# A change to a kernel

A Trainium2 kernel in Tile for eight cores. Each change is traced through the code before it is run; then its result is given, and at the end why.

## The inputs

From the reference program:

~~~python
kernel_name = 'mk_seq_preln_d2_jaxref_r4_515e0a'
~~~

The reference program's inputs, by name, type and shape, before any split over the cores:

~~~text
L0_attn_x: bfloat16 [4, 1024, 256]
L0_attn_W_in: bfloat16 [256, 1024]
L0_attn_W_A: bfloat16 [512, 16]
L0_attn_W_B: bfloat16 [512, 16]
L0_attn_W_C: bfloat16 [512, 16]
L0_attn_W_out: bfloat16 [512, 256]
L0_attn_norm_w: bfloat16 [512]
L0_ffn_gate_w: bfloat16 [8, 256]
L0_ffn_gate_b: bfloat16 [8]
L0_ffn_w1: bfloat16 [8, 256, 512]
L0_ffn_b1: bfloat16 [8, 512]
L0_ffn_w2: bfloat16 [8, 512, 256]
L0_ffn_b2: bfloat16 [8, 256]
L1_attn_W_qkv: bfloat16 [768, 256]
L1_attn_W_o: bfloat16 [256, 256]
L1_ffn_Wr: bfloat16 [256, 16]
L1_ffn_Wg: bfloat16 [16, 256, 128]
L1_ffn_Wu: bfloat16 [16, 256, 128]
L1_ffn_Wd: bfloat16 [16, 128, 256]
L1_ffn_Sg: bfloat16 [256, 256]
L1_ffn_Su: bfloat16 [256, 256]
L1_ffn_Sd: bfloat16 [256, 256]
~~~

## The kernel

This version passes the check below. Lines that stand in the diff are not repeated here, as marked.

~~~python
from contextlib import ExitStack
import numpy as np
from concourse import mybir, bass
from concourse.replica_groups import get_hbm_peer
F32, BF, FP, I32 = mybir.dt.float32, mybir.dt.bfloat16, mybir.dt.float16, mybir.dt.int32
A = mybir.AluOpType
AF = mybir.ActivationFunctionType
AX = mybir.AxisListType
GROUPS = [list(range(8))]
def input_shard_spec():
    return {"L0_attn_x": (("core_a", "core_b"), None, None)}
def _tables():
    p = np.arange(128)
    rope = np.zeros((2, 128, 512), np.float32)
    inv = 10000.0 ** (np.arange(0, 16, 2) / 16.0)
    for h in range(2):
        pos = np.concatenate([(2 * j + h) * 128 + np.arange(128) for j in range(4)])
        ang = pos[None, :] / inv[:, None]
        r = p % 32
        for q in range(128):
            d = r[q] % 16
            if r[q] < 16:
                rope[h, q] = np.cos(ang[d // 2])
            else:
                rope[h, q] = np.sin(ang[d // 2]) * (-1.0 if d % 2 == 0 else 1.0)
    sel = np.zeros((2, 128, 2, 4, 8), np.float32)
    bias = np.full((2, 128, 8), -1e4, np.float32)
    for h in range(2):
        own = lambda i: 2 * i + h
        oth = lambda i: 2 * i + 1 - h
        for q in range(128):
            g = q // 32
            for o, src in ((0, own(g)), (1, oth(g))):
                for j in range(4):
                    if src < own(j):
                        bias[h, q, o * 4 + j] = 0.0
                        for i in range(4):
                            sel[h, q, o, j, i] = float(src < own(i) < own(j))
# ... lines 39 to 45 stand in the diff
    mC[0:32, :64] = 0
    mB[0:32, :64] = 0
    mC[32:64, 64:] = 0
    mB[32:64, 64:] = 0
    mC[64:96, 64:] = 0
# ... lines 51 to 62 stand in the diff
def kernel(tc, ins, outs):
    nc = tc.nc
    v, s, g, te, sy = nc.vector, nc.scalar, nc.gpsimd, nc.tensor, nc.sync
    out = outs[0]
    percore_np, shared_np = _tables()
    d_percore = nc.inline_tensor(percore_np, name="percore")
    d_shared = nc.inline_tensor(shared_np, name="sharedtab")
    NPC, NSH = percore_np.shape[2], shared_np.shape[1]
    with tc.sbuf_pool(name="const", bufs=1) as cp, \
            tc.tile_pool(name="work", bufs=2) as wp, ExitStack() as es, ExitStack() as ep_, ExitStack() as top:
        pp = fpool = None
        def psphase(name):
            nonlocal pp
            ep_.pop_all().close()
            pp = ep_.enter_context(tc.tile_pool(name="ps_" + name, bufs=2, space=bass.MemoryType.PSUM, reuse_waits="tile"))
        def phase(name):
            nonlocal fpool
# ... lines 80 to 112 stand in the diff
        sy.dma_start(out=gb[:], in_=ins["L0_ffn_gate_b"].rearrange("(o e) -> o e", o=1))
        b2 = cp.tile([8, 256], BF, name="b2")
        sy.dma_start(out=b2[:], in_=ins["L0_ffn_b2"][:, :])
        w1 = cp.tile([128, 8, 2, 512], BF, name="w1")
# ... lines 117 to 126 stand in the diff
        wg = cp.tile([128, 18, 2, 128], BF, name="wg")
        wu = cp.tile([128, 18, 2, 128], BF, name="wu")
        wd = cp.tile([128, 18, 256], BF, name="wd")
        for n, t in (("g", wg), ("u", wu)):
            for e in range(0, 16, 8):
                sy.dma_start(out=t[:, e:e + 8], in_=ins["L1_ffn_W" + n][e:e + 8].rearrange("e (k p) m -> p e k m", p=128))
            for k in range(2):
                sy.dma_start(out=t[:, 16:18, k, :],
# ... lines 135 to 230 stand in the diff
            for k in range(2):
                te.matmul(pa[:], w_in[:, k, c * 128:(c + 1) * 128], xT[:, k], start=(k == 0), stop=(k == 1))
            for k in range(2):
                te.matmul(pz[:], w_in[:, k, 512 + c * 128:512 + (c + 1) * 128], xT[:, k], start=(k == 0), stop=(k == 1))
            ta = wp.tile([128, 512], FP, name="ta", tag="ta")
            tz = wp.tile([128, 512], FP, name="tz", tag="tz")
            s.activation(out=ta[:], in_=pa[:], func=AF.Tanh, scale=0.5)
            s.activation(out=tz[:], in_=pz[:], func=AF.Tanh, scale=0.5)
            u = wp.tile([128, 512], F32, name="u", tag="u")
            v.scalar_tensor_tensor(out=u[:], in0=ta[:], scalar=1.0, in1=pa[:], op0=A.add, op1=A.mult)
            v.scalar_tensor_tensor(out=xi[:, c], in0=tz[:], scalar=1.0, in1=u[:], op0=A.add, op1=A.mult)
        pA, pB, pC = psbig(), psbig(), psbig()
        for i, p in enumerate((pA, pB, pC)):
            for c in range(4):
                te.matmul(p[:], wrep[:, i, c].rearrange("p a b -> p (a b)"), xi[:, c], start=(c == 0), stop=(c == 3))
        xt = fpool.tile([128, 4, 512], FP, name="xt")
        for j in range(4):
            t = pstr()
            for c in range(4):
                te.transpose(t[:, c * 128:(c + 1) * 128], xi[:, c, j * 128:(j + 1) * 128], idh[:])
            (s.copy if j % 2 else v.tensor_copy)(out=xt[:, j], in_=t[:])
        ea = fpool.tile([128, 512], F32, name="ea")
        v.tensor_scalar(out=ea[:], in0=pA[:], scalar1=0.25, scalar2=0.0, op0=A.mult, op1=A.min)
        v.tensor_scalar(out=ea[:], in0=ea[:], scalar1=-5.0, scalar2=None, op0=A.max)
# ... lines 255 to 261 stand in the diff
        D = fpool.tile([128, 4, 128], F32, name="D")
        v.tensor_tensor(out=D[:], in0=L[:], in1=bc(R[:], 2, 128), op=A.subtract)
        dC = fpool.tile([128, 4, 128], F32, name="dC")
        dB = fpool.tile([128, 4, 128], F32, name="dB")
        mCb = bc(mC.rearrange("p (o t) -> p o t", o=1), 1, 4)
        mBb = bc(mB.rearrange("p (o t) -> p o t", o=1), 1, 4)
        v.scalar_tensor_tensor(out=dC[:], in0=D[:], scalar=40.0, in1=mCb, op0=A.min, op1=A.add)
        v.scalar_tensor_tensor(out=dB[:], in0=D[:], scalar=-40.0, in1=mBb, op0=A.max, op1=A.add)
        E0 = fpool.tile([128, 4, 128], F32, name="E0")
        s.activation(out=dC[:], in_=dC[:], func=AF.Exp)
        s.activation(out=dB[:], in_=dB[:], func=AF.Exp, scale=-1.0)
        s.activation(out=E0[:], in_=L[:], func=AF.Exp)
        r4 = lambda p: p[:].rearrange("p (j t) -> p j t", j=4)
        v.tensor_tensor(out=dC[:], in0=dC[:], in1=r4(pC), op=A.mult)
        v.tensor_tensor(out=dB[:], in0=dB[:], in1=r4(pB), op=A.mult)
        v.tensor_tensor(out=E0[:], in0=E0[:], in1=r4(pC), op=A.mult)
        bps = psbig()
        bend = fpool.tile([128, 4, 32], FP, name="bend")
        for j in range(4):
            te.transpose(bps[:, j * 32:(j + 1) * 32], dB[96:128, j, :], identf[96:128, 96:128])
        v.tensor_copy(out=bend[:], in_=bps[:, 0:128].rearrange("p (j n) -> p j n", j=4))
        sps = psbig()
        for j in range(4):
            te.matmul(sps[32 * j:32 * j + 32, :], bend[:, j], xt[:, j], start=True, stop=True, tile_position=(0, 32 * j))
        xs = fpool.tile([128, 520], FP, name="xs")
        v.tensor_copy(out=xs[:, 0:512], in_=sps[:])
# ... lines 288 to 295 stand in the diff
        M = fpool.tile([128, 4, 128], FP, name="M")
        v.tensor_tensor(out=M[:], in0=r4(mps), in1=bc(causT.rearrange("p (o t) -> p o t", o=1), 1, 4), op=A.mult)
        T8 = fpool.tile([128, 1, 8], F32, name="T8")
        v.tensor_copy(out=T8[:, 0, 0:4], in_=L[:, :, 127])
        v.tensor_tensor(out=T8[:, 0, 4:8], in0=xr[:, 512:516], in1=xr[:, 516:520], op=A.add)
        W = fpool.tile([128, 8, 1], F32, name="W")
        Wt = fpool.tile([128, 8, 8], F32, name="Wt")
        v.tensor_tensor(out=Wt[:], in0=sel, in1=bc(T8[:], 1, 8), op=A.mult)
        v.tensor_reduce(out=W[:, :, 0], in_=Wt[:], axis=AX.X, op=A.add)
        v.tensor_tensor(out=W[:, :, 0], in0=W[:, :, 0], in1=wbias, op=A.add)
        s.activation(out=W[:], in_=W[:], func=AF.Exp)
        G = fpool.tile([128, 2, 4, 128], FP, name="G")
        for o in range(2):
            v.tensor_tensor(out=G[:, o], in0=E0[:], in1=bc(W[:, 4 * o:4 * o + 4], 2, 128), op=A.mult)
        yT = fpool.tile([128, 4, 512], FP, name="yT")
        ysq = fpool.tile([128, 4, 512], BF, name="ysq")
        for c in range(4):
            yp = psbig()
            cs = slice(c * 128, (c + 1) * 128)
            for j in range(4):
                te.matmul(yp[:, j * 128:(j + 1) * 128], xt[:, j, cs], M[:, j], start=(j == 0), stop=False, skip_group_check=True)
            for j in range(4):
                te.matmul(yp[:, j * 128:(j + 1) * 128], xs[:, cs], G[:, 0, j], start=False, stop=False, skip_group_check=True)
                te.matmul(yp[:, j * 128:(j + 1) * 128], xr[:, cs], G[:, 1, j], start=False, stop=(j == 3), skip_group_check=True)
            v.tensor_copy(out=yT[:, c], in_=yp[:])
            s.activation(out=ysq[:, c], in_=yp[:], func=AF.Square)
        ssp = psbig()
        for j in range(4):
            for c in range(4):
                te.matmul(ssp[:, j:j + 1], ysq[:, c, j * 128:(j + 1) * 128], onesb[:, 0:1], start=(c == 0), stop=(c == 3))
        ms = wp.tile([128, 4], F32, name="ms", tag="ms")
        v.tensor_scalar(out=ms[:], in0=ssp[:, 0:4], scalar1=1.0 / 512, scalar2=4096.0 * float(np.finfo(np.float32).eps),
                        op0=A.mult, op1=A.add)
        rms = wp.tile([128, 4], F32, name="rms", tag="rms")
        g.tensor_tensor(out=rms[:], in0=ms[:], in1=mhalf[:], op=A.pow)
        for j in range(4):
            op = psbig()
# ... lines 333 to 492 stand in the diff
~~~

## The check

Each version is built for the chip and then run in the instruction-level simulator with its race detector on. The run must end, and the outputs must be finite and agree with the reference within bounds. A version can fail by a data race, a semaphore race, a deadlock, NaN or inf, wrong values, a read of memory that it has not written, or a refusal by the build. The simulator fills memory that was never written with NaN and refuses most reads of bytes that still belong to an earlier tile. Tile gives a tile its slot at its first write; tiles of one tag take their slots in the order in which the code first writes them, while other ready work may be reordered; a deadlock over slots is found when the kernel is built.

## Change 1, to the kernel above

~~~diff
--- before.py
+++ after.py
@@ -39,7 +39,9 @@
                             sel[h, q, o, j, 4 + i] = float(src < oth(i) < own(j))
     hb = np.zeros((2, 128, 1), np.float32)
     hb[0] = -1e30
-    percore = np.concatenate([rope, sel.reshape(2, 128, 64), bias, hb], axis=2)
+    hm = np.zeros((2, 128, 1), np.float32)
+    hm[1] = 1.0
+    percore = np.concatenate([sel.reshape(2, 128, 64), bias, hb, hm, rope], axis=2)
     t = np.arange(128)
     mC = np.full((128, 128), -1e4, np.float32)
     mB = np.full((128, 128), 1e4, np.float32)
@@ -51,12 +53,8 @@
     mB[64:96, :64] = 0
     mB[96:128, :] = 0
     causal_T = (t[:, None] <= t[None, :]).astype(np.float32)
-    reset = np.ones((128, 512), np.float32)
-    reset[:, ::128] = 0
-    shared = np.concatenate([mC, mB, causal_T, reset], axis=1)
-    diag = np.where(t[None, :] <= t[:, None], 0.0, -1e30).astype(np.float32)
     ident = np.eye(128, dtype=np.float32)
-    shared = np.concatenate([shared, diag, ident], axis=1)
+    shared = np.concatenate([ident, mC, mB, causal_T], axis=1)
     return percore.astype(np.float32), shared.astype(np.float32)
 class K:
     pass
@@ -80,33 +78,35 @@
             psphase(name)
             es.pop_all().close()
             fpool = es.enter_context(tc.tile_pool(name="sb_" + name, bufs=1, reuse_waits="tile"))
-        def swap(cc, dst, src, sem):
+        def swap(dst, src, sem):
             for arm in tc.SwitchCoreId([mybir.EngineType.Pool], n=128):
                 peer = get_hbm_peer(arm.pa)
                 cc.remote_dma(dst, src, remote_sem=sem, pid=peer.peer_pid, routing_id=peer.peer_routing_id,
                               dma_engine_mask=peer.peer_dma_mask)
+        KV = 4 * 256 + 2 * 272
         xr = cp.tile([128, 520], FP, name="xr")
-        kv_r = cp.tile([128, 12, 256], FP, name="kv_r")
-        every = cp.tile([128, 8, 4, 256], BF, name="every")
-        cc = top.enter_context(tc.collective(replica_groups=GROUPS, shared_outs=[xr[:], kv_r[:], every[:]], sems=3))
+        kv_r = [cp.tile([128, KV], FP, name="kv_r%d" % i) for i in range(2)]
+        every = [cp.tile([128, 8, 2, 256], BF, name="every%d" % i) for i in range(2)]
+        cc = top.enter_context(tc.collective(replica_groups=GROUPS, sems=5,
+                                             shared_outs=[xr[:]] + [t[:] for t in kv_r + every]))
         phase("a")
         h = sy.partition_id() % 2
-        x0b = fpool.tile([128, 4, 256], BF, name="x0b")
+        x0b = cp.tile([128, 4, 256], BF, name="x0b")
         xv = ins["L0_attn_x"].rearrange("b (j h p) d -> (b h) p j d", h=2, p=128)
         sy.dma_start(out=x0b[:], in_=xv[bass.ds(h, 1), :, :, :].rearrange("o p j d -> p (o j) d"))
+        sh = cp.tile([128, NSH], F32, name="sh")
+        s.dma_start(out=sh[:], in_=d_shared[:, :])
+        w_in = fpool.tile([128, 2, 1024], BF, name="w_in")
+        sy.dma_start(out=w_in[:], in_=ins["L0_attn_W_in"].rearrange("(k p) m -> p k m", p=128))
+        wabc = fpool.tile([128, 3, 4, 16], BF, name="wabc")
+        for i, n in enumerate("ABC"):
+            (s if i == 1 else sy).dma_start(out=wabc[:, i], in_=ins["L0_attn_W_" + n].rearrange("(c p) n -> p c n", p=128))
         pc = cp.tile([128, NPC], F32, name="pc")
         sy.dma_start(out=pc[:], in_=d_percore[bass.ds(h, 1), :, :].rearrange("o p f -> p (o f)"))
-        sh = cp.tile([128, NSH], F32, name="sh")
-        s.dma_start(out=sh[:], in_=d_shared[:, :])
-        w_in = cp.tile([128, 2, 1024], BF, name="w_in")
-        s.dma_start(out=w_in[:], in_=ins["L0_attn_W_in"].rearrange("(k p) m -> p k m", p=128))
-        wabc = cp.tile([128, 3, 4, 16], BF, name="wabc")
-        for i, n in enumerate("ABC"):
-            sy.dma_start(out=wabc[:, i], in_=ins["L0_attn_W_" + n].rearrange("(c p) n -> p c n", p=128))
-        w_out = cp.tile([128, 4, 256], BF, name="w_out")
-        sy.dma_start(out=w_out[:], in_=ins["L0_attn_W_out"].rearrange("(c p) n -> p c n", p=128))
         rows = cp.tile([52, 128], BF, name="rows")
         sy.dma_start(out=rows[0:4, :], in_=ins["L0_attn_norm_w"].rearrange("(c p) -> c p", p=128))
+        w_out = fpool.tile([128, 4, 256], BF, name="w_out")
+        sy.dma_start(out=w_out[:], in_=ins["L0_attn_W_out"].rearrange("(c p) n -> p c n", p=128))
         sy.dma_start(out=rows[4:36, :], in_=ins["L0_ffn_b1"].rearrange("e (c p) -> (e c) p", p=128))
         sy.dma_start(out=rows[36:52, :], in_=ins["L0_ffn_gate_w"].rearrange("e (c p) -> (e c) p", p=128))
         gb = cp.tile([1, 8], BF, name="gb")
@@ -117,10 +117,10 @@
         w2 = cp.tile([128, 8, 4, 256], BF, name="w2")
         for e in range(0, 8, 2):
             sy.dma_start(out=w1[:, e:e + 2], in_=ins["L0_ffn_w1"][e:e + 2].rearrange("e (k p) m -> p e k m", p=128))
-            s.dma_start(out=w2[:, e:e + 2], in_=ins["L0_ffn_w2"][e:e + 2].rearrange("e (k p) m -> p e k m", p=128))
-        wqkv = fpool.tile([128, 6, 256], BF, name="wqkv")
+            sy.dma_start(out=w2[:, e:e + 2], in_=ins["L0_ffn_w2"][e:e + 2].rearrange("e (k p) m -> p e k m", p=128))
+        wqkv = cp.tile([128, 6, 256], BF, name="wqkv")
         sy.dma_start(out=wqkv[:], in_=ins["L1_attn_W_qkv"].rearrange("(o p) i -> p o i", p=128))
-        wo = fpool.tile([128, 2, 256], BF, name="wo")
+        wo = cp.tile([128, 2, 256], BF, name="wo")
         sy.dma_start(out=wo[:], in_=ins["L1_attn_W_o"].rearrange("(o p) i -> p o i", p=128))
         wr = cp.tile([128, 2, 16], BF, name="wr")
         sy.dma_start(out=wr[:], in_=ins["L1_ffn_Wr"].rearrange("(k p) n -> p k n", p=128))
@@ -135,96 +135,60 @@
                              in_=ins["L1_ffn_S" + n][k * 128:(k + 1) * 128, :].rearrange("p (q m) -> p q m", q=2))
         sy.dma_start(out=wd[:, 0:16], in_=ins["L1_ffn_Wd"].rearrange("e p m -> p e m"))
         sy.dma_start(out=wd[:, 16:18], in_=ins["L1_ffn_Sd"].rearrange("(q p) m -> p q m", p=128))
-        rope = pc[:, 0:512]
-        sel = pc[:, 512:576].rearrange("p (a i) -> p a i", i=8)
-        wbias = pc[:, 576:584]
-        hbias = pc[:, 584:585]
-        mC, mB, causT = sh[:, 0:128], sh[:, 128:256], sh[:, 256:384]
-        reset = sh[:, 384:896]
-        diagm, identf = sh[:, 896:1024], sh[:, 1024:1152]
+        sel = pc[:, 0:64].rearrange("p (a i) -> p a i", i=8)
+        wbias = pc[:, 64:72]
+        hmask = pc[:, 73:74]
+        rope = pc[:, 74:586]
+        identf, mC, mB, causT = (sh[:, i * 128:(i + 1) * 128] for i in range(4))
         idh = cp.tile([128, 128], FP, name="idh")
         v.tensor_copy(out=idh[:], in_=identf)
-        idb = cp.tile([128, 128], BF, name="idb")
-        v.tensor_copy(out=idb[:], in_=identf)
-        diagb = cp.tile([128, 128], BF, name="diagb")
-        v.tensor_copy(out=diagb[:], in_=diagm)
-        othb = cp.tile([128, 128], BF, name="othb")
-        v.tensor_scalar(out=othb[:], in0=causT, scalar1=0.0, scalar2=hbias, op0=A.mult, op1=A.add)
         mhalf = cp.tile([128, 4], F32, name="mhalf")
-        v.memset(mhalf[:], -0.5)
+        g.memset(mhalf[:], -0.5)
         onesb = cp.tile([128, 16], BF, name="onesb")
-        v.memset(onesb[:], 1.0)
+        g.memset(onesb[:], 1.0)
+        ones1 = cp.tile([1, 128], BF, name="ones1")
+        g.memset(ones1[:], 1.0)
+        zero1 = cp.tile([1, 272], BF, name="zero1")
+        g.memset(zero1[:], 0.0)
+        reset = fpool.tile([128, 512], F32, name="reset")
+        g.memset(reset[:], 1.0)
+        g.memset(reset[:, 0:512:128], 0.0)
+        wrep = fpool.tile([128, 3, 4, 4, 32], BF, name="wrep")
+        g.memset(wrep[:], 0.0)
         def bc(ap, dim, n):
             shape = list(ap.shape)
             shape[dim] = n
             return ap.to_broadcast(shape) if hasattr(ap, "to_broadcast") else ap.broadcast(dim, n)
         def psbig(name="big"):
-            return pp.tile([128, 512], F32, name=name, tag="big", bufs=4)
+            return pp.tile([128, 512], F32, name=name, tag="big")
         def pstr(dt=FP, shape=(128, 512)):
-            return pp.tile(list(shape), dt, name="tr", tag="tr", bufs=2)
-        rowsT_ps = pstr(BF, (128, 64))
-        te.transpose(rowsT_ps[:, 0:52], rows[:], idb[0:52, 0:52])
-        rowsT = cp.tile([128, 52], F32, name="rowsT")
-        v.tensor_copy(out=rowsT[:], in_=rowsT_ps[:, 0:52])
-        gateT = cp.tile([128, 2, 8], BF, name="gateT")
-        v.tensor_copy(out=gateT[:].rearrange("p k e -> p e k"), in_=rowsT[:, 36:52].rearrange("p (e k) -> p e k", k=2))
-        wrep = cp.tile([128, 3, 4, 4, 32], BF, name="wrep")
-        g.memset(wrep[:], 0.0)
+            return pp.tile(list(shape), dt, name="tr", tag="tr")
         for i in range(3):
-            for gg in range(4):
-                g.tensor_copy(out=wrep[:, i, :, gg, 0:16], in_=wabc[:, i])
-        wout = cp.tile([128, 4, 256], FP, name="wout")
-        for c in range(4):
-            v.tensor_scalar(out=wout[:, c], in0=w_out[:, c], scalar1=rowsT[:, c:c + 1], scalar2=None, op0=A.mult)
-        wqk = cp.tile([128, 2, 8, 4, 32], BF, name="wqk")
-        wv = cp.tile([128, 2, 256], BF, name="wv")
-        woT = cp.tile([128, 2, 256], BF, name="woT")
-        for o in range(6):
-            for k in range(2):
-                t = pstr(BF, (128, 128))
-                te.transpose(t[:], wqkv[:, o, k * 128:(k + 1) * 128], idb[:])
-                if o < 4:
-                    dst = wqk[:, k, 2 * o:2 * o + 2]
-                    src = t[:].rearrange("p (c h d) -> p c h d", c=2, h=4)
-                    v.tensor_copy(out=dst[:, :, :, 0:16], in_=src)
-                    for a in range(2):
-                        v.tensor_copy(out=dst[:, :, :, 16 + a:32:2], in_=src[:, :, :, 1 - a:16:2])
-                else:
-                    v.tensor_copy(out=wv[:, k, (o - 4) * 128:(o - 3) * 128], in_=t[:])
-        for o in range(2):
-            for k in range(2):
-                t = pstr(BF, (128, 128))
-                te.transpose(t[:], wo[:, o, k * 128:(k + 1) * 128], idb[:])
-                v.tensor_copy(out=woT[:, k, o * 128:(o + 1) * 128], in_=t[:])
-        blk_ps = psbig()
-        blk = cp.tile([128, 128], FP, name="blk")
-        bl = blk[:].rearrange("p (h a d) -> p h a d", h=4, a=2)
-        idv = identf.rearrange("p (h a d) -> p h a d", h=4, a=2)
-        for a in range(2):
-            v.tensor_tensor(out=bl[:, :, a], in0=idv[:, :, 0], in1=idv[:, :, 1], op=A.add)
-        def layernorm_T(x, name):
-            xn = wp.tile([128, 4, 256], FP, name="xn_" + name, tag="xn", bufs=1)
-            xT = cp.tile([128, 2, 512], FP, name="xT_" + name)
-            st = wp.tile([128, 4, 6], F32, name="st", tag="st")
-            mv = wp.tile([128, 4, 2], F32, name="mv", tag="mv")
-            rs = wp.tile([128, 4], F32, name="rs", tag="rs")
-            for j in range(4):
-                v.bn_stats(out=st[:, j], in_=x[:, j])
-                v.bn_aggr(out=mv[:, j], in_=st[:, j])
+            v.tensor_copy(out=wrep[:, i, :, :, 0:16], in_=bc(wabc[:, i].rearrange("p c (o n) -> p c o n", o=1), 2, 4))
+        def layernorm_T(x, slots, name):
+            n = len(slots)
+            a = slots[0]
+            xn = wp.tile([128, n, 256], FP, name="xn_" + name, tag="xn%d" % n)
+            xT = cp.tile([128, 2, n * 128], FP, name="xT_" + name)
+            st = wp.tile([128, n, 6], F32, name="st", tag="st%d" % n)
+            mv = wp.tile([128, n, 2], F32, name="mv", tag="mv%d" % n)
+            rs = wp.tile([128, n], F32, name="rs", tag="rs%d" % n)
+            for i, j in enumerate(slots):
+                v.bn_stats(out=st[:, i], in_=x[:, j])
+                v.bn_aggr(out=mv[:, i], in_=st[:, i])
             v.tensor_scalar(out=rs[:], in0=mv[:, :, 1], scalar1=1e-5, scalar2=None, op0=A.add)
-            r2 = wp.tile([128, 4], F32, name="r2", tag="r2")
-            g.tensor_tensor(out=r2[:], in0=rs[:], in1=mhalf[:], op=A.pow)
-            for j in range(4):
-                v.tensor_scalar(out=xn[:, j], in0=x[:, j], scalar1=mv[:, j, 0:1], scalar2=r2[:, j:j + 1],
+            g.tensor_tensor(out=rs[:], in0=rs[:], in1=mhalf[:, 0:n], op=A.pow)
+            for i, j in enumerate(slots):
+                v.tensor_scalar(out=xn[:, i], in0=x[:, j], scalar1=mv[:, i, 0:1], scalar2=rs[:, i:i + 1],
                                 op0=A.subtract, op1=A.mult)
             for k in range(2):
-                t = pstr()
-                for j in range(4):
-                    te.transpose(t[:, j * 128:(j + 1) * 128], xn[:, j, k * 128:(k + 1) * 128], idh[:])
+                t = pstr(FP, (128, n * 128))
+                for i in range(n):
+                    te.transpose(t[:, i * 128:(i + 1) * 128], xn[:, i, k * 128:(k + 1) * 128], idh[:])
                 (s.copy if k else v.tensor_copy)(out=xT[:, k], in_=t[:])
             return xT
         x1 = cp.tile([128, 4, 256], F32, name="x1")
-        xT = layernorm_T(x0b, "a")
+        xT = layernorm_T(x0b, range(4), "a")
         xi = fpool.tile([128, 4, 512], FP, name="xi")
         for c in range(4):
             pa, pz = psbig(), psbig()
@@ -255,7 +219,7 @@
         s.activation(out=ea[:], in_=ea[:], func=AF.Exp)
         L = fpool.tile([128, 4, 128], F32, name="L")
         Lf = L[:].rearrange("p j t -> p (j t)")
-        v.tensor_tensor_scan(out=Lf, data0=reset, data1=ea[:], initial=0.0, op0=A.mult, op1=A.subtract)
+        v.tensor_tensor_scan(out=Lf, data0=reset[:], data1=ea[:], initial=0.0, op0=A.mult, op1=A.subtract)
         R = fpool.tile([128, 4, 1], F32, name="R")
         for gg, idx in ((0, 31), (1, 95), (2, 63), (3, 127)):
             v.tensor_copy(out=R[32 * gg:32 * gg + 32], in_=L[32 * gg:32 * gg + 32, :, idx:idx + 1])
@@ -288,8 +252,19 @@
         v.tensor_copy(out=xs[:, 512:516], in_=L[:, :, 127])
         v.tensor_tensor(out=xs[:, 516:520], in0=L[:, :, 127], in1=xs[:, 512:516], op=A.subtract)
         if True:
-            swap(cc, xr[:], xs[:], cc.sems[0])
+            swap(xr[:], xs[:], cc.sems[0])
             cc.wait_inc(cc.sems[0], 16, acquire=[xr[:]])
+        idb = cp.tile([128, 128], BF, name="idb")
+        v.tensor_copy(out=idb[:], in_=identf)
+        rowsT_ps = pstr(BF, (128, 64))
+        te.transpose(rowsT_ps[:, 0:52], rows[:], idb[0:52, 0:52])
+        rowsT = cp.tile([128, 52], F32, name="rowsT")
+        v.tensor_copy(out=rowsT[:], in_=rowsT_ps[:, 0:52])
+        gateT = cp.tile([128, 2, 8], BF, name="gateT")
+        v.tensor_copy(out=gateT[:].rearrange("p k e -> p e k"), in_=rowsT[:, 36:52].rearrange("p (e k) -> p e k", k=2))
+        wout = fpool.tile([128, 4, 256], FP, name="wout")
+        for c in range(4):
+            v.tensor_scalar(out=wout[:, c], in0=w_out[:, c], scalar1=rowsT[:, c:c + 1], scalar2=None, op0=A.mult)
         mps = psbig()
         for j in range(4):
             te.matmul(mps[:, j * 128:(j + 1) * 128], dB[:, j], dC[:, j], start=True, stop=True)
@@ -333,160 +308,230 @@
             for c in range(4):
                 te.matmul(op[:, 0:256], yT[:, c, j * 128:(j + 1) * 128], wout[:, c], start=(c == 0), stop=(c == 3))
             v.scalar_tensor_tensor(out=x1[:, j], in0=op[:, 0:256], scalar=rms[:, j:j + 1], in1=x0b[:, j], op0=A.mult, op1=A.add)
-        def router(xT, wgate, ne, bias):
+        phase("b")
+        pmain = pp
+        def psbig(name="big", shape=(128, 512), dt=F32):
+            return pmain.tile(list(shape), dt, name=name, tag="big", bufs=3)
+        def pstr(dt=FP, shape=(128, 512)):
+            return psbig("tr", shape, dt)
+        def pssp(shape):
+            return pmain.tile(list(shape), F32, name="sp", tag="sp", bufs=2)
+        GS = ((0, 1), (2, 3))
+        def router(xT, wgate, ne, bias, name):
             lp = psbig()
-            for j in range(4):
-                o = lp[:, j * ne:(j + 1) * ne]
+            for i in range(2):
+                o = lp[:, i * ne:(i + 1) * ne]
                 for k in range(2):
-                    te.matmul(o, xT[:, k, j * 128:(j + 1) * 128], wgate[:, k], start=(k == 0), stop=(k == 1 and bias is None))
+                    te.matmul(o, xT[:, k, i * 128:(i + 1) * 128], wgate[:, k], start=(k == 0), stop=(k == 1 and bias is None))
                 if bias is not None:
                     te.matmul(o, ones1[:], bias[:], start=False, stop=True)
-            lg = wp.tile([128, 4, ne], F32, name="lg", tag="lg%d" % ne)
-            v.tensor_copy(out=lg[:], in_=lp[:, 0:4 * ne].rearrange("p (j e) -> p j e", j=4))
-            top8 = wp.tile([128, 4, 8], F32, name="top", tag="top%d" % ne)
-            for j in range(4):
-                v.max(out=top8[:, j], in_=lg[:, j])
-            z = wp.tile([128, 4, ne], F32, name="z", tag="z%d" % ne)
+            lg = wp.tile([128, 2, ne], F32, name="lg", tag="lg%d" % ne)
+            v.tensor_copy(out=lg[:], in_=lp[:, 0:2 * ne].rearrange("p (j e) -> p j e", j=2))
+            top8 = wp.tile([128, 2, 8], F32, name="top", tag="top%d" % ne)
+            for i in range(2):
+                v.max(out=top8[:, i], in_=lg[:, i])
+            z = wp.tile([128, 2, ne], F32, name="z", tag="z%d" % ne)
             v.tensor_tensor(out=z[:], in0=lg[:], in1=bc(top8[:, :, 0:1], 2, ne), op=A.subtract)
             s.activation(out=z[:], in_=z[:], func=AF.Exp)
-            sm = wp.tile([128, 4, 1], F32, name="sm", tag="sm%d" % ne)
+            sm = wp.tile([128, 2, 1], F32, name="sm", tag="sm%d" % ne)
             v.tensor_reduce(out=sm[:, :, 0], in_=z[:], axis=AX.X, op=A.add)
             v.reciprocal(out=sm[:], in_=sm[:])
             v.tensor_tensor(out=z[:], in0=z[:], in1=bc(sm[:], 2, ne), op=A.mult)
-            cw = cp.tile([128, 4, ne], F32, name="cw%d" % ne)
+            cw = cp.tile([128, 2, ne], F32, name="cw" + name)
             v.tensor_tensor(out=cw[:], in0=lg[:], in1=bc(top8[:, :, 1:2], 2, ne), op=A.is_ge)
             v.tensor_tensor(out=cw[:], in0=cw[:], in1=z[:], op=A.mult)
-            return cw
-        ones1 = cp.tile([1, 128], BF, name="ones1")
-        v.memset(ones1[:], 1.0)
-        xT = layernorm_T(x1, "b")
-        cw = router(xT, gateT, 8, gb)
-        cwb = wp.tile([128, 4, 8], FP, name="cwb", tag="cwb")
-        v.tensor_copy(out=cwb[:], in_=cw[:])
-        cwT_ps = pstr(FP, (8, 512))
-        for j in range(4):
-            te.transpose(cwT_ps[:, j * 128:(j + 1) * 128], cwb[:, j], idh[:])
-        cwT = cp.tile([8, 512], FP, name="cwT")
-        v.tensor_copy(out=cwT[:], in_=cwT_ps[:])
+            cwb = wp.tile([128, 2, ne], FP, name="cwb", tag="cwb%d" % ne)
+            v.tensor_copy(out=cwb[:], in_=cw[:])
+            cwT_ps = pstr(FP, (ne, 256))
+            for i in range(2):
+                te.transpose(cwT_ps[:, i * 128:(i + 1) * 128], cwb[:, i], idh[:])
+            cwT = cp.tile([ne, 256], FP, name="cwT" + name)
+            v.tensor_copy(out=cwT[:], in_=cwT_ps[:])
+            return cw, cwT
         x2 = cp.tile([128, 4, 256], F32, name="x2")
-        for j in range(4):
+        def moe0(gi):
+            S = GS[gi]
+            xT = layernorm_T(x1, S, "b%d" % gi)
+            cw, cwT = router(xT, gateT, 8, gb, "a%d" % gi)
             bp = psbig()
-            te.matmul(bp[:, 0:256], cwT[:, j * 128:(j + 1) * 128], b2[:], start=True, stop=True)
-            v.tensor_tensor(out=x2[:, j], in0=bp[:, 0:256], in1=x1[:, j], op=A.add)
-        for e in range(8):
-            hT = wp.tile([128, 4, 512], FP, name="hT", tag="hT")
-            for c in range(4):
-                hp = psbig()
+            for i, j in enumerate(S):
+                te.matmul(bp[:, i * 256:(i + 1) * 256], cwT[:, i * 128:(i + 1) * 128], b2[:], start=True, stop=True)
+            v.tensor_tensor(out=x2[:, S[0]:S[0] + 2], in0=bp[:].rearrange("p (j d) -> p j d", j=2), in1=x1[:, S[0]:S[0] + 2], op=A.add)
+            for e in range(8):
+                hT = wp.tile([128, 4, 256], FP, name="hT", tag="hT", bufs=3)
+                hp = pssp([128, 4, 256])
+                for c in range(4):
+                    for k in range(2):
+                        te.matmul(hp[:, c], w1[:, e, k, c * 128:(c + 1) * 128], xT[:, k], start=(k == 0), stop=(k == 1))
+                    bcol = rowsT[:, 4 + e * 4 + c:5 + e * 4 + c]
+                    if c >= 2:
+                        v.tensor_scalar(out=hT[:, c], in0=hp[:, c], scalar1=bcol, scalar2=0.0, op0=A.add, op1=A.max)
+                    else:
+                        s.activation(out=hT[:, c], in_=hp[:, c], func=AF.Relu, bias=bcol)
+                ep = psbig()
+                for i, j in enumerate(S):
+                    for c in range(4):
+                        te.matmul(ep[:, i * 256:(i + 1) * 256], hT[:, c, i * 128:(i + 1) * 128], w2[:, e, c], start=(c == 0), stop=(c == 3))
+                for i, j in enumerate(S):
+                    v.scalar_tensor_tensor(out=x2[:, j], in0=ep[:, i * 256:(i + 1) * 256], scalar=cw[:, i, e:e + 1], in1=x2[:, j],
+                                           op0=A.mult, op1=A.add)
+        wqk = cp.tile([128, 2, 8, 4, 32], BF, name="wqk")
+        wv = cp.tile([128, 2, 256], BF, name="wv")
+        woT = cp.tile([128, 2, 256], BF, name="woT")
+        blk = cp.tile([128, 128], FP, name="blk")
+        def attn_weights():
+            for o in range(6):
+                t = pstr(BF, (128, 256))
                 for k in range(2):
-                    te.matmul(hp[:], w1[:, e, k, c * 128:(c + 1) * 128], xT[:, k], start=(k == 0), stop=(k == 1))
-                bcol = rowsT[:, 4 + e * 4 + c:5 + e * 4 + c]
-                if c % 4 == 3:
-                    v.tensor_scalar(out=hT[:, c], in0=hp[:], scalar1=bcol, scalar2=0.0, op0=A.add, op1=A.max)
+                    te.transpose(t[:, k * 128:(k + 1) * 128], wqkv[:, o, k * 128:(k + 1) * 128], idb[:])
+                for k in range(2):
+                    if o < 4:
+                        dst = wqk[:, k, 2 * o:2 * o + 2]
+                        src = t[:, k * 128:(k + 1) * 128].rearrange("p (c h d) -> p c h d", c=2, h=4)
+                        v.tensor_copy(out=dst[:, :, :, 0:16], in_=src)
+                        for a in range(2):
+                            v.tensor_copy(out=dst[:, :, :, 16 + a:32:2], in_=src[:, :, :, 1 - a:16:2])
+                    else:
+                        v.tensor_copy(out=wv[:, k, (o - 4) * 128:(o - 3) * 128], in_=t[:, k * 128:(k + 1) * 128])
+            for o in range(2):
+                t = pstr(BF, (128, 256))
+                for k in range(2):
+                    te.transpose(t[:, k * 128:(k + 1) * 128], wo[:, o, k * 128:(k + 1) * 128], idb[:])
+                v.tensor_copy(out=woT[:, :, o * 128:(o + 1) * 128], in_=t[:].rearrange("p (k m) -> p k m", k=2))
+            bl = blk[:].rearrange("p (h a d) -> p h a d", h=4, a=2)
+            idv = identf.rearrange("p (h a d) -> p h a d", h=4, a=2)
+            for a in range(2):
+                v.tensor_tensor(out=bl[:, :, a], in0=idv[:, :, 0], in1=idv[:, :, 1], op=A.add)
+        kv_s = [cp.tile([128, KV], FP, name="kv_s%d" % i) for i in range(2)]
+        qT = cp.tile([128, 4, 512], FP, name="qT")
+        vm = cp.tile([128, 4, 272], FP, name="vm")
+        def kview(t):
+            return t[:, 0:1024].rearrange("p (c t) -> p c t", c=4)
+        def vview(t):
+            return t[:, 1024:KV].rearrange("p (i h d) -> p i h d", i=2, h=16)
+        def qkv(gi):
+            S = GS[gi]
+            xT = layernorm_T(x2, S, "c%d" % gi)
+            rp = bc(rope[:, gi * 256:(gi + 1) * 256].rearrange("p (o t) -> p o t", o=1), 1, 2)
+            for cc2 in (2, 3, 0, 1):
+                qp = psbig("qp", (128, 2, 256))
+                for a in range(2):
+                    for k in range(2):
+                        te.matmul(qp[:, a], wqk[:, k, 2 * cc2 + a].rearrange("p a b -> p (a b)"), xT[:, k], start=(k == 0), stop=(k == 1))
+                if cc2 < 2:
+                    v.tensor_tensor(out=qT[:, 2 * cc2:2 * cc2 + 2, gi * 256:(gi + 1) * 256], in0=qp[:], in1=rp, op=A.mult)
                 else:
-                    s.activation(out=hT[:, c], in_=hp[:], func=AF.Relu, bias=bcol)
-            for j in range(4):
-                ep = pp.tile([128, 512], F32, name="ep", tag="ep", bufs=2)
-                for c in range(4):
-                    te.matmul(ep[:, 0:256], hT[:, c, j * 128:(j + 1) * 128], w2[:, e, c], start=(c == 0), stop=(c == 3))
-                v.scalar_tensor_tensor(out=x2[:, j], in0=ep[:, 0:256], scalar=cw[:, j, e:e + 1], in1=x2[:, j], op0=A.mult, op1=A.add)
-        phase("at")
-        xT = layernorm_T(x2, "c")
-        qT = fpool.tile([128, 4, 512], FP, name="qT")
-        ks = fpool.tile([128, 4, 512], FP, name="ks")
-        kv_s = fpool.tile([128, 12, 512 // 2], FP, name="kv_s")
-        kS = kv_s[:, 0:8].rearrange("p a b -> p (a b)").rearrange("p (c t) -> p c t", c=4)
-        kR = kv_r[:, 0:8].rearrange("p a b -> p (a b)").rearrange("p (c t) -> p c t", c=4)
-        vS, vR = kv_s[:, 8:12], kv_r[:, 8:12]
-        for c in range(8):
-            qp = psbig()
-            for k in range(2):
-                te.matmul(qp[:], wqk[:, k, c].rearrange("p a b -> p (a b)"), xT[:, k], start=(k == 0), stop=(k == 1))
-            if c < 4:
-                v.tensor_tensor(out=qT[:, c], in0=qp[:], in1=rope, op=A.mult)
-            else:
-                v.tensor_tensor(out=ks[:, c - 4], in0=qp[:], in1=rope, op=A.mult)
-                kp = psbig()
-                te.matmul(kp[:], blk[:], ks[:, c - 4], start=True, stop=True)
-                s.copy(out=kS[:, c - 4], in_=kp[:])
-        for j in range(4):
-            vp = psbig()
-            for k in range(2):
-                te.matmul(vp[:, 0:256], xT[:, k, j * 128:(j + 1) * 128], wv[:, k], start=(k == 0), stop=(k == 1))
-            s.copy(out=vS[:, j], in_=vp[:, 0:256])
-        if True:
-            swap(cc, kv_r[:], kv_s[:], cc.sems[1])
-            cc.wait_inc(cc.sems[1], 16, acquire=[kv_r[:]])
-        att = fpool.tile([128, 4, 256], FP, name="att")
-        psphase("b")
-        for j in range(4):
-            for hd in range(16):
-                c, r = hd // 4, 32 * (hd % 4)
-                n = (j + 1) * 128
-                sp = pp.tile([128, 2, 512], F32, name="sp", tag="sp", bufs=2)
-                lq = qT[r:r + 32, c, j * 128:(j + 1) * 128]
-                te.matmul(sp[:, 0, 0:n], lq, kS[r:r + 32, c, 0:n], start=True, stop=False, skip_group_check=True)
-                te.matmul(sp[:, 0, n - 128:n], idb[:], diagb[:], start=False, stop=True, skip_group_check=True)
-                te.matmul(sp[:, 1, 0:n], lq, kR[r:r + 32, c, 0:n], start=True, stop=False, skip_group_check=True)
-                te.matmul(sp[:, 1, n - 128:n], idb[:], othb[:], start=False, stop=True, skip_group_check=True)
-                mx = wp.tile([128, 2], F32, name="mx", tag="mx", bufs=4)
-                v.tensor_reduce(out=mx[:, 0:1], in_=sp[:, :, 0:n], axis=AX.XY, op=A.max)
-                v.tensor_scalar(out=mx[:, 1:2], in0=mx[:, 0:1], scalar1=-0.25, scalar2=None, op0=A.mult)
-                pr = wp.tile([128, 2, 512], FP, name="pr", tag="pr", bufs=3)
-                dn = wp.tile([128, 1], F32, name="dn", tag="dn", bufs=4)
-                s.activation(out=pr[:, :, 0:n], in_=sp[:, :, 0:n], func=AF.Exp, scale=0.25, bias=mx[:, 1:2], accum_out=dn[:])
-                pt = wp.tile([128, 2, 512], FP, name="pt", tag="pt", bufs=3)
-                tp = pp.tile([128, 2, 512], FP, name="tp", tag="tr", bufs=2)
-                for o in range(2):
-                    for kk in range(j + 1):
-                        te.transpose(tp[:, o, kk * 128:(kk + 1) * 128], pr[:, o, kk * 128:(kk + 1) * 128], idh[:])
-                v.tensor_copy(out=pt[:, :, 0:n], in_=tp[:, :, 0:n])
-                ap_ = pp.tile([128, 512], F32, name="ap_", tag="ep", bufs=2)
-                for o in range(2):
-                    for kk in range(j + 1):
-                        te.matmul(ap_[:, 0:16], pt[:, o, kk * 128:(kk + 1) * 128], (vS, vR)[o][:, kk, hd * 16:hd * 16 + 16],
-                                  start=(o == 0 and kk == 0), stop=(o == 1 and kk == j))
-                v.reciprocal(out=dn[:], in_=dn[:])
-                v.tensor_scalar(out=att[:, j, hd * 16:hd * 16 + 16], in0=ap_[:, 0:16], scalar1=dn[:], scalar2=None, op0=A.mult)
+                    ks = wp.tile([128, 2, 256], FP, name="ks", tag="ks")
+                    v.tensor_tensor(out=ks[:], in0=qp[:], in1=rp, op=A.mult)
+                    kp = psbig("kp", (128, 2, 256))
+                    te.matmul(kp[:].rearrange("p a t -> p (a t)"), blk[:], ks[:].rearrange("p a t -> p (a t)"), start=True, stop=True)
+                    s.copy(out=kview(kv_s[gi])[:, 2 * cc2 - 4:2 * cc2 - 2], in_=kp[:])
+            vS = vview(kv_s[gi])
+            g.memset(vS[:, :, :, 16:17], 1.0)
+            vp = psbig("vp", (128, 2, 256))
+            for i in range(2):
+                for k in range(2):
+                    te.matmul(vp[:, i], xT[:, k, i * 128:(i + 1) * 128], wv[:, k], start=(k == 0), stop=(k == 1))
+            s.copy(out=vS[:, :, :, 0:16], in_=vp[:].rearrange("p i (h d) -> p i h d", h=16))
+            swap(kv_r[gi][:], kv_s[gi][:], cc.sems[1 + gi])
+            cc.wait_inc(cc.sems[1 + gi], 16, acquire=[kv_r[gi][:]])
+            g.tensor_scalar(out=vm[:, 2 * gi:2 * gi + 2], in0=kv_r[gi][:, 1024:KV].rearrange("p (i d) -> p i d", i=2),
+                            scalar1=hmask, scalar2=None, op0=A.mult)
+        att = cp.tile([128, 4, 256], FP, name="att")
+        dn = cp.tile([128, 4, 16], F32, name="dn")
         x3 = cp.tile([128, 4, 256], F32, name="x3")
-        for j in range(4):
+        def attend(j):
+            pv = pmain.tile([128, 512], F32, name="pv", tag="pv", bufs=1)
+            te.matmul(pv[:, 0:272], ones1[:], zero1[:], start=True, stop=False, skip_group_check=True)
+            pvv = pv[:, 0:272].rearrange("p (h d) -> p h d", h=16)
+            for r2 in (0, 2):
+                blocks = [(c, kk, o) for c in range(4) for kk in range(j + 1) for o in range(2)]
+                for b0 in range(0, len(blocks), 4):
+                    grp = blocks[b0:b0 + 4]
+                    sp = pssp([128, 2, 512])
+                    for bi, (c, kk, o) in enumerate(grp):
+                        kt = kview((kv_s, kv_r)[o][kk // 2])
+                        for a in range(2):
+                            r = 32 * (r2 + a)
+                            te.matmul(sp[:, a, bi * 128:(bi + 1) * 128], kt[r:r + 32, c, (kk % 2) * 128:(kk % 2 + 1) * 128],
+                                      qT[r:r + 32, c, j * 128:(j + 1) * 128], start=True, stop=True)
+                    pr = wp.tile([128, 2, 512], BF, name="pr", tag="pr", bufs=4)
+                    s.activation(out=pr[:], in_=sp[:], func=AF.Exp, scale=0.25)
+                    for bi, (c, kk, o) in enumerate(grp):
+                        bs = slice(bi * 128, (bi + 1) * 128)
+                        if kk == j and o == 0:
+                            g.affine_select(out=pr[:, :, bs], in_=pr[:, :, bs], pattern=[[0, 2], [1, 128]], compare_op=A.is_ge,
+                                            fill=0.0, base=0, channel_multiplier=-1)
+                    for bi, (c, kk, o) in enumerate(grp):
+                        bs = slice(bi * 128, (bi + 1) * 128)
+                        for a in range(2):
+                            hd = c * 4 + r2 + a
+                            if o == 0:
+                                rhs = vview(kv_s[kk // 2])[:, kk % 2, hd]
+                            elif kk < j:
+                                rhs = vview(kv_r[kk // 2])[:, kk % 2, hd]
+                            else:
+                                rhs = vm[:, kk, hd * 17:hd * 17 + 17]
+                            te.matmul(pvv[:, hd], pr[:, a, bs], rhs, start=False, stop=(kk == j and o == 1), skip_group_check=True)
+            v.reciprocal(out=dn[:, j], in_=pvv[:, :, 16])
+            v.tensor_tensor(out=att[:, j].rearrange("p (h d) -> p h d", h=16), in0=pvv[:, :, 0:16],
+                            in1=bc(dn[:, j].rearrange("p (h o) -> p h o", o=1), 2, 16), op=A.mult)
             t = pstr(FP, (128, 2, 128))
             for k in range(2):
                 te.transpose(t[:, k], att[:, j, k * 128:(k + 1) * 128], idh[:])
             aT = wp.tile([128, 2, 128], FP, name="aT", tag="aT")
             v.tensor_copy(out=aT[:], in_=t[:])
-            op = pp.tile([128, 512], F32, name="op", tag="ep", bufs=2)
+            op = psbig()
             for k in range(2):
                 te.matmul(op[:, 0:256], aT[:, k], woT[:, k], start=(k == 0), stop=(k == 1))
             v.tensor_tensor(out=x3[:, j], in0=op[:, 0:256], in1=x2[:, j], op=A.add)
-        phase("c")
-        xT = layernorm_T(x3, "d")
-        cw = router(xT, wr, 16, None)
-        for e in range(18):
-            gp, up = psbig(), psbig()
-            for k in range(2):
-                te.matmul(gp[:], wg[:, e, k], xT[:, k], start=(k == 0), stop=(k == 1))
-            for k in range(2):
-                te.matmul(up[:], wu[:, e, k], xT[:, k], start=(k == 0), stop=(k == 1))
-            th = wp.tile([128, 512], FP, name="th", tag="ta")
-            s.activation(out=th[:], in_=gp[:], func=AF.Tanh, scale=0.5)
-            u = wp.tile([128, 512], F32, name="u2", tag="u")
-            v.scalar_tensor_tensor(out=u[:], in0=th[:], scalar=1.0, in1=gp[:], op0=A.add, op1=A.mult)
-            hh = wp.tile([128, 512], FP, name="hh", tag="hh")
-            v.scalar_tensor_tensor(out=hh[:], in0=u[:], scalar=0.5, in1=up[:], op0=A.mult, op1=A.mult)
-            for j in range(4):
-                ep = pp.tile([128, 512], F32, name="ep2", tag="ep", bufs=2)
-                te.matmul(ep[:, 0:256], hh[:, j * 128:(j + 1) * 128], wd[:, e], start=True, stop=True)
+        def moe1(gi):
+            S = GS[gi]
+            xT = layernorm_T(x3, S, "d%d" % gi)
+            cw, cwT = router(xT, wr, 16, None, "b%d" % gi)
+            cwd = nc.dram_tensor("cwd%d" % gi, [16, 256], FP)
+            sy.dma_start(out=cwd[:, :], in_=cwT[:])
+            cwB = wp.tile([128, 16, 256], FP, name="cwB", tag="cwB", bufs=1)
+            sy.dma_start(out=cwB[:].rearrange("p e t -> p (e t)"), in_=bass.AP(cwd, 0, [[0, 128], [1, 4096]]))
+            hs = []
+            for e in (16, 0, 2, 4, 6, 8, 10, 12, 14):
+                gp, up = psbig("gp", (128, 2, 256)), psbig("up", (128, 2, 256))
+                for w_, p_ in ((wg, gp), (wu, up)):
+                    for a in range(2):
+                        for k in range(2):
+                            te.matmul(p_[:, a], w_[:, e + a, k], xT[:, k], start=(k == 0), stop=(k == 1))
+                th = wp.tile([128, 2, 256], FP, name="th", tag="th")
+                s.activation(out=th[:], in_=gp[:], func=AF.Tanh, scale=0.5)
+                u = wp.tile([128, 2, 256], F32, name="u2", tag="u")
+                v.scalar_tensor_tensor(out=u[:], in0=th[:], scalar=1.0, in1=gp[:], op0=A.add, op1=A.mult)
+                hh = wp.tile([128, 2, 256], FP, name="hh", tag="hh", bufs=10)
+                v.scalar_tensor_tensor(out=hh[:], in0=u[:], scalar=0.5, in1=up[:], op0=A.mult, op1=A.mult)
                 if e < 16:
-                    v.scalar_tensor_tensor(out=x3[:, j], in0=ep[:, 0:256], scalar=cw[:, j, e:e + 1], in1=x3[:, j], op0=A.mult, op1=A.add)
-                else:
-                    v.tensor_tensor(out=x3[:, j], in0=ep[:, 0:256], in1=x3[:, j], op=A.add)
-        mine = fpool.tile([128, 4, 256], BF, name="mine")
-        v.tensor_copy(out=mine[:], in_=x3[:])
-        if True:
-            n = cc.remote_dma_broadcast_einops(every[:].rearrange("p r j d -> p r (j d)"), mine[:].rearrange("p j d -> p (j d)"),
-                                               remote_sem=cc.sems[2], repeat="R p f -> S p R f")
-            cc.wait_inc(cc.sems[2], n, acquire=[every[:]])
-        for b in range(4):
-            for hh_ in range(2):
-                eng = (sy, s)[hh_]
-                eng.dma_start(out=out[b].rearrange("(j h p) d -> h p j d", h=2, p=128)[hh_], in_=every[:, 2 * b + hh_])
+                    g.tensor_tensor(out=hh[:], in0=hh[:], in1=cwB[:, e:e + 2], op=A.mult)
+                hs.append((e, hh))
+            acc = psbig("acc", (128, 2, 256))
+            for i in range(2):
+                for q, (e, hh) in enumerate(hs):
+                    for a in range(2):
+                        te.matmul(acc[:, i], hh[:, a, i * 128:(i + 1) * 128], wd[:, e + a], start=(q == 0 and a == 0), stop=(q == 8 and a == 1))
+            mine = cp.tile([128, 2, 256], BF, name="mine%d" % gi)
+            v.tensor_tensor(out=mine[:], in0=acc[:], in1=x3[:, S[0]:S[0] + 2], op=A.add)
+            ev = every[gi]
+            n = cc.remote_dma_broadcast_einops(ev[:].rearrange("p r j d -> p r (j d)"), mine[:].rearrange("p j d -> p (j d)"),
+                                               remote_sem=cc.sems[3 + gi], repeat="R p f -> S p R f")
+            cc.wait_inc(cc.sems[3 + gi], n, acquire=[ev[:]])
+            for b in range(4):
+                for h2 in range(2):
+                    o4 = out[b].rearrange("(j h p) d -> h p j d", h=2, p=128)
+                    sy.dma_start(out=o4[h2][:, S[0]:S[0] + 2], in_=ev[:, 2 * b + h2])
+        moe0(0)
+        attn_weights()
+        qkv(0)
+        moe0(1)
+        attend(0)
+        attend(1)
+        qkv(1)
+        moe1(0)
+        attend(2)
+        attend(3)
+        moe1(1)
~~~

### Trace

1. Hunks in the diff's order.
 - Tables: `percore` becomes sel, bias, hb, hm, rope; `shared` becomes ident, mC, mB, causal_T.
 - Setup: `kv_r` and `every` are split in two, `sems=5`; `x0b` goes to `cp`, and `w_in`, `wabc`, `w_out` to `fpool`.
 - DMA: w2 loads move to the sync queue; `wqkv` and `wo` go to `cp`.
 - Prologue: slices of `pc` and `sh` are renumbered; `reset` and `wrep` are built on chip; phase-a `psbig` and `pstr` lose their explicit `bufs`; `layernorm_T` takes slots.
 - Scan reads `reset[:]`.
 - After the first swap: `idb`, `rowsT`, `gateT` and `wout` are built there.
 - Tail: `phase("b")` with tags big 3, sp 2, pv 1, then `moe0`, `attn_weights`, `qkv`, `attend` and `moe1` on slot pairs.

2. Table offsets. The widths are 64+8+1+1+512 = 586. `sel` is 0:64, `wbias` 64:72, hb 72, `hmask = pc[:, 73:74]`, `rope = pc[:, 74:586]`. `sh` has four blocks of 128, in the order of the unpacking. All agree.

3. Phase-a PSUM. The pool default is `bufs=2`, so big has 2 banks and tr 2. `pA, pB, pC = psbig(), psbig(), psbig()` asks for three tiles on two slots. Does pC wait for ever? pA is read only by the first `ea` tensor_scalar, which needs pA alone. The `xt` copies stand before it in the code and need transposes written after pC's matmuls. In plain program order that would be a cycle through PE and Vector. The transposes write tag tr, not big, so they are ready work and may go ahead of pC, and `ea` needs nothing of pC. pA is then released and pC takes its slot. pB is released at `dB*r4(pB)`, and `bps` needs the finished dB, so it follows naturally. sps takes pC's slot after the E0 product. mps takes the slot of bps after `bend`. No cycle remains.

4. Phase-b PSUM. big is 3 × 1 bank, sp is 2 × 4096 B = 4 banks, pv is 1: 8 banks, all of PSUM exactly. The `ps_a` pool is closed by `psphase` before, and `layernorm_T` picks up the rebound `pstr`.

5. Row tiles in `attend`. For r2=0, a=0 reads partitions 0:32 and writes `sp[:, 0]`; a=1 reads 32:64 and writes `sp[:, 1]`. Each `sp[:, a]` is 512 fp32, one whole bank, so the two row tiles never share a bank inside a tile. For r2=2 the rows are 64 and 96, in a newly granted tile whose earlier reader has finished. The Trainium skill's PSUM page forbids two row tiles in one bank at once; the bank per `a` meets that.

6. Accumulation in pv. The opening `te.matmul(pv[:, 0:272], ones1[:], zero1[:], start=True, ...)` sets the bits of 272 columns on all 128 partitions, with K=1. Sixteen heads interleave with `start=False`, so none clears another's bits. For j=0 there are 8 blocks, two groups of 4; for j=3 there are 32 blocks, eight groups; every group is full, so `pr` has no unwritten column. The same check on `hp`: c=1's start clears bits in c=0's bank only after c=0 has finished both k. `acc` finishes i=0 (18 matmuls) before i=1 starts.

7. Masks. `affine_select` has value t − p on [key, query], keeping query ≥ key: causal. For the peer's block kk=j, rhs is `vm`, scaled by hmask: 0 for h=0 (peer token 2j+1 is later), 1 for h=1 (2j is earlier). The ones column is scaled too, so the denominator agrees. The softmax runs without a maximum; on normalised activations the exponent 0.25·s is not shown to be large, and BF16 has fp32's range.

8. Layouts. `KV` = 1024+544 = 1568. `vview` divides 544 into 2×16×17. Columns 0:16 come from vp and 16 from `memset(..., 1.0)`, so `kv_s` is full before `swap`. Head hd = 4c + r2 + a matches rows 32·(hd % 4). `qkv` order 2,3 writes k pairs 0:2 and 2:4; 0,1 write q. `attend(0)` and `attend(1)` touch only kk 0 and 1, half 0; `attend(2)` comes after `qkv(1)`. Each half has its own receive buffer and semaphore: `sems[1+gi]`, `sems[3+gi]`, indices up to 4 of 5.

9. Slot cycles. hh has 10 slots and 9 tiles live until `acc`; `moe1(1)` waits for earlier `acc` reads, which depend on nothing later. gp and up use two of three big slots. pv is freed by its two Vector reads before the next attend. The order of big, sp and pv follows the calls, and `moe0(1)` needs nothing from `attend(0)`. No cycle.

10. DRAM bounce. `cwd` is written by one sync DMA and read by a second through `bass.AP(cwd, 0, ...)`. The DMA page says that one queue does not order these. An edge on the DRAM tensor is needed; it names the same handle, and tracked accesses are the builder's task. The printed lines do not decide it beyond that.

11. SBUF. `cp` sums to about 143,300 B: weights w1, w2 32,768 and wg, wu, wd 27,648; every 16,384; kv_r and kv_s 12,544; the rest smaller. `wp` is about 54,000 B: hh 10,240, cwB 8,192, pr 8,192, u, ta and tz 8,192, hT 6,144, xn4 4,096 and others. In phase b that is about 197,300 B against about 212,800 usable. Phase a's `fpool` is about 47,000 B and is closed before kv_s, qT, x2, wqk, the later xT and hh are written. By live bytes, phase a needs roughly 103,000 + 15,000 + 47,000, which fits. If every pool were reserved at its whole size from its opening, 244,000 B would be asked and the build would refuse. The text states slots at first write; how a whole pool is reserved is not shown. This stays the chief doubt.

12. Operands. GpSimd gets only SBUF: `vm`, `hh`, `pr`, `rs`, `rms`, memsets. Vector takes one PSUM tensor per instruction. Matmuls mixing BF and FP appear already in `w_in` with `xT`. `rowsT`, `gateT` and `wout` are written before `moe0` and the output projection read them.

13. Weighing. Values, masks, bits and slot orders all close. The riskiest new PSUM access is pv, closed by the zero matmul with `start=True`; the open points are SBUF reservation and the edge over `cwd`. The forecast is a pass, with real doubt on space.

Verdict before the run: it passes the check (chance of passing: 57 in 100).

### Result

The version was refused by the build.

~~~text
ValueError: Not enough space for pool "sb_a" with 46 kb per partition, max_allocated=0 in MemoryType.SB. There was 14.8125 kb per partition left
Pool allocated at kernel.py:94
~~~

## Trying a fix

Step 11 named this: whole pools are reserved. `sb_a` asks 46 kb beside `cp` and `wp`, 14.8125 kb is left, so 31.1875 kb is missing. The empty phase-b `fpool` can take the `wp` tags hh, cwB, pr, hT and ks, 34 kb together, unused in phase a.

~~~diff
--- before.py
+++ after.py
@@ -359,5 +359,5 @@
             v.tensor_tensor(out=x2[:, S[0]:S[0] + 2], in0=bp[:].rearrange("p (j d) -> p j d", j=2), in1=x1[:, S[0]:S[0] + 2], op=A.add)
             for e in range(8):
-                hT = wp.tile([128, 4, 256], FP, name="hT", tag="hT", bufs=3)
+                hT = fpool.tile([128, 4, 256], FP, name="hT", tag="hT", bufs=3)
                 hp = pssp([128, 4, 256])
                 for c in range(4):
@@ -422,5 +422,5 @@
                     v.tensor_tensor(out=qT[:, 2 * cc2:2 * cc2 + 2, gi * 256:(gi + 1) * 256], in0=qp[:], in1=rp, op=A.mult)
                 else:
-                    ks = wp.tile([128, 2, 256], FP, name="ks", tag="ks")
+                    ks = fpool.tile([128, 2, 256], FP, name="ks", tag="ks", bufs=2)
                     v.tensor_tensor(out=ks[:], in0=qp[:], in1=rp, op=A.mult)
                     kp = psbig("kp", (128, 2, 256))
@@ -456,5 +456,5 @@
                             te.matmul(sp[:, a, bi * 128:(bi + 1) * 128], kt[r:r + 32, c, (kk % 2) * 128:(kk % 2 + 1) * 128],
                                       qT[r:r + 32, c, j * 128:(j + 1) * 128], start=True, stop=True)
-                    pr = wp.tile([128, 2, 512], BF, name="pr", tag="pr", bufs=4)
+                    pr = fpool.tile([128, 2, 512], BF, name="pr", tag="pr", bufs=4)
                     s.activation(out=pr[:], in_=sp[:], func=AF.Exp, scale=0.25)
                     for bi, (c, kk, o) in enumerate(grp):
@@ -492,5 +492,5 @@
             cwd = nc.dram_tensor("cwd%d" % gi, [16, 256], FP)
             sy.dma_start(out=cwd[:, :], in_=cwT[:])
-            cwB = wp.tile([128, 16, 256], FP, name="cwB", tag="cwB", bufs=1)
+            cwB = fpool.tile([128, 16, 256], FP, name="cwB", tag="cwB", bufs=1)
             sy.dma_start(out=cwB[:].rearrange("p e t -> p (e t)"), in_=bass.AP(cwd, 0, [[0, 128], [1, 4096]]))
             hs = []
@@ -505,5 +505,5 @@
                 u = wp.tile([128, 2, 256], F32, name="u2", tag="u")
                 v.scalar_tensor_tensor(out=u[:], in0=th[:], scalar=1.0, in1=gp[:], op0=A.add, op1=A.mult)
-                hh = wp.tile([128, 2, 256], FP, name="hh", tag="hh", bufs=10)
+                hh = fpool.tile([128, 2, 256], FP, name="hh", tag="hh", bufs=10)
                 v.scalar_tensor_tensor(out=hh[:], in0=u[:], scalar=0.5, in1=up[:], op0=A.mult, op1=A.mult)
                 if e < 16:
~~~

hh 10, cwB 8, pr 8, hT 6 and ks 2 kb leave `wp`, so 48.8125 kb stands against the 46 kb of `sb_a`. The phase-b pool needs 34 kb in the same space. Slot counts are unchanged; their first writes now also wait for phase-a users, all earlier in the code. The edge over `cwd` and the three tiles on two phase-a PSUM slots remain untested, which keeps the odds moderate. Chance of passing: 70 in 100.

The patched version passed the check.

The run confirms that 34 kb moved out of `wp` makes room; it was not run on a chip. The patch cures the refusal. It gives up some freedom: early `hT` and `pr` writes may wait for phase-a users of the same bytes. The new count leaves 2.8125 kb over, so of the five moves only that of `ks` (2 kb) could be spared by itself; this was not run. `qT`, `kv_s`, `x2` and `x3` in `cp` are other tiles that could move. The pass also covers `cwd` and the phase-a PSUM slots, called "untested" before the run.

## Why change 1 failed

The build's message, whose 14.8125 kb left agrees with step 11's full sums for `cp` and `wp`, bears out the rule: a pool is reserved whole and keeps its bytes while it is open, so slots granted at first write make no room for another pool.

Before the change, `qT`, `ks`, `kv_s` and `att` lay in `fpool` after `phase("at")`, in bytes that the closed phase-a pool had given back, and `hh` had only the pool's two slots. The change put late buffers into `cp` and `wp`, which stay open throughout.

On a chip. The build refuses this version, so no program exists and nothing reaches a chip.

The trace in hindsight. Step 11 went wrong. It reached "244,000 B would be asked and the build would refuse" but preferred "By live bytes, phase a needs roughly 103,000 + 15,000 + 47,000, which fits", treating `kv_s`, `qT`, `x2`, `wqk` as absent until written. Its sums were nearly right; the assumption about reservation was unchecked.

The code pointed the other way. `const` and `work` are opened in the outer `with`, `phase` closes `es` before opening the next pool, and the removed lines made `qT` and `kv_s` with `fpool.tile` after `phase("at")`. Such closing and reopening suggests that a pool holds its bytes while open.

Step 13 then forecast a pass although step 11's total exceeded the usable SBUF, about 212,800 B, by about 31,000 B. The three big tiles on two slots, which step 3 rightly found free of a cycle, and the `cwd` bounce, which step 10 left open, stand unchanged in the patched version, which passed.

To carry over. When a change adds tiles, moves them between pools or raises `bufs`, add the full size of every pool open at once, each tag times its `bufs`, and compare that with the usable SBUF in every phase; bytes live at a moment are not the measure.
